# A change to a kernel

A Trainium2 kernel in Tile. Each change is traced through the code before it is run; then its result is given, and at the end why.

## The inputs

From the reference program:

~~~python
kernel_name = 'mk_decoder_preln_d1_seqx_r8_c8e0a4'
~~~

The reference program's inputs, by name, type and shape:

~~~text
x: float32 [32, 128, 128]
ctx_768: float32 [32, 128, 96]
L0_attn_Wh: float32 [128, 128]
L0_attn_bh: float32 [128]
L0_attn_Wq: float32 [128, 128]
L0_attn_bq: float32 [128]
L0_attn_Wk: float32 [128, 128]
L0_attn_bk: float32 [128]
L0_attn_Wv: float32 [128, 128]
L0_attn_bv: float32 [128]
L0_attn_beta: float32 [128]
L0_attn_ln_w: float32 [128]
L0_attn_ln_b: float32 [128]
L0_attn_Wo: float32 [128, 128]
L0_attn_bo: float32 [128]
L0_xattn_Wq: float32 [128, 1024]
L0_xattn_Wk: float32 [96, 1024]
L0_xattn_Wv: float32 [96, 1024]
L0_xattn_Wo: float32 [1024, 128]
L0_xattn_bo: float32 [128]
L0_ffn_gate_w: float32 [128, 8]
L0_ffn_sh_gate: float32 [128, 256]
L0_ffn_sh_up: float32 [128, 256]
L0_ffn_sh_down: float32 [256, 128]
L0_ffn_rt_gate: float32 [8, 128, 256]
L0_ffn_rt_up: float32 [8, 128, 256]
L0_ffn_rt_down: float32 [8, 256, 128]
~~~

## The kernel

This version passes the check below. Parts that the changes do not touch are left out, as marked.

~~~python
from contextlib import ExitStack
import concourse.bass as bass
import concourse.tile as tile
from concourse import mybir
from concourse.masks import make_identity, make_upper_triangular
from concourse._compat import with_exitstack
F32 = mybir.dt.float32
I32 = mybir.dt.int32
U32 = mybir.dt.uint32
AF = mybir.ActivationFunctionType
ALU = mybir.AluOpType
AX = mybir.AxisListType
P = 128
EPS = 1e-5
class InTurn:
    def __init__(self, tc, engine):
        self.tc, self.engine, self.on, self.last = tc, engine, False, None
    def __getattr__(self, name):
        def issue(*operands, **more):
            make = getattr(self.engine, name)
            if not self.on:
                return make(*operands, **more)
            if self.last is None:
                self.last = make(*operands, **more)
            else:
                with self.tc.issue_after(self.last.ins):
                    self.last = make(*operands, **more)
            return self.last
        return issue
@with_exitstack
def kernel_body(
    ctx: ExitStack,
    tc: tile.TileContext,
    x: bass.AP,
    enc: bass.AP,
    a_wh: bass.AP,
    a_bh: bass.AP,
    a_wq: bass.AP,
    a_bq: bass.AP,
    a_wk: bass.AP,
    a_bk: bass.AP,
    a_wv: bass.AP,
    a_bv: bass.AP,
    a_beta: bass.AP,
    a_lnw: bass.AP,
    a_lnb: bass.AP,
    a_wo: bass.AP,
    a_bo: bass.AP,
    c_wq: bass.AP,
    c_wk: bass.AP,
    c_wv: bass.AP,
    c_wo: bass.AP,
    c_bo: bass.AP,
    gate_w: bass.AP,
    sh_gate: bass.AP,
    sh_up: bass.AP,
    sh_down: bass.AP,
    rt_gate: bass.AP,
    rt_up: bass.AP,
    rt_down: bass.AP,
    out: bass.AP,
):
    nc = tc.nc
    B, S, D = x.shape
    DE = enc.shape[2]
    INNER = c_wq.shape[1]
    NE, _, FF = rt_gate.shape
    HA = 16
    DA = D // HA
    HX = 16
    DH = INNER // HX
    NJ = INNER // P
    GT = 4
    NG = B // GT
    GW = GT * S
    NC = FF // P
    CAP = B * S
    NT = B * S // P + NE - 1
    WROW = 2 * FF
    XROW = D + 4
    QSCALE = 1.0 / float(DH) ** 0.5
    const = ctx.enter_context(tc.tile_pool(name="const", bufs=1))
    small = ctx.enter_context(tc.tile_pool(name="small", bufs=4))
    ps_big = ctx.enter_context(
        tc.tile_pool(name="ps_big", bufs=1, space=bass.MemoryType.PSUM)
    )
    dram = ctx.enter_context(
        tc.tile_pool(name="dram", bufs=1, space=bass.MemoryType.DRAM)
    )
    ps_mm = ctx.enter_context(
        tc.tile_pool(name="ps_mm", bufs=6, space=bass.MemoryType.PSUM)
    )
    def big(name):
        return ps_big.tile([P, 2, 512], F32, tag="big", name=name)
    def bank(name):
        return ps_mm.tile([P, 512], F32, tag="mm", name=name)
    xg = []
    def load_x(g):
        t = const.tile([P, GT, D], F32, tag=f"x{g}", name=f"x{g}")
        nc.sync.dma_start(
            out=t, in_=x[g * GT : (g + 1) * GT].rearrange("b s d -> s b d")
        )
        xg.append(t)
    load_x(0)
    load_x(1)
    ident = const.tile([P, P], F32, tag="ident", name="ident")
# ... lines 107 to 112 stand in the diff
    make_upper_triangular(nc, before, 1.0, diag=False)
    zero8 = const.tile([P, NE], F32, tag="zero8", name="zero8")
    nc.gpsimd.memset(zero8, 0.0)
    region = const.tile([P, NE], F32, tag="region", name="region")
    for e in range(NE):
        nc.gpsimd.memset(region[:, e : e + 1], float(e * CAP))
    fill = const.tile([P, CAP // P], F32, tag="fill", name="fill")
    nc.gpsimd.iota(
        fill,
        [[P, CAP // P]],
        base=0,
        channel_multiplier=0,
        allow_small_or_imprecise_dtypes=True,
    )
    tileno = const.tile([P, NT], F32, tag="tileno", name="tileno")
    nc.gpsimd.iota(
        tileno,
        [[1, NT]],
        base=0,
        channel_multiplier=0,
        allow_small_or_imprecise_dtypes=True,
    )
    rank = const.tile([P, NE], F32, tag="rank", name="rank")
    for e in range(NE):
        nc.gpsimd.memset(rank[:, e : e + 1], float(NE - e))
    hsel = const.tile([P, HA], F32, tag="hsel", name="hsel")
    hmask = const.tile([P, D + HA], F32, tag="hmask", name="hmask")
    second_part = ctx.enter_context(ExitStack())
    pb = second_part.enter_context(tc.tile_pool(name="pb", bufs=3))
    pe = second_part.enter_context(tc.tile_pool(name="pe", bufs=2))
    pq = second_part.enter_context(tc.tile_pool(name="pq", bufs=8))
    first_part = ctx.enter_context(ExitStack())
    wa = first_part.enter_context(tc.tile_pool(name="wa", bufs=1))
    wq_a = wa.tile([P, D], F32, tag="wq_a", name="wq_a")
    wkv_a = wa.tile([P, 2 * D], F32, tag="wkv_a", name="wkv_a")
    bkv_r = wa.tile([P, 2 * D], F32, tag="bkv_r", name="bkv_r")
# ... lines 149 to 153 left out
    def column(src, name, queue):
        t = wa.tile([P, 1], F32, tag=name, name=name)
        queue.dma_start(out=t, in_=src.rearrange("(p o) -> p o", o=1))
# ... lines 157 to 159 left out
    def load_e(g):
        if g < NG:
# ... lines 162 to 167 left out
    wk_x = const.tile([DE, INNER], F32, tag="wk_x", name="wk_x")
# ... lines 169 to 180 left out
    def late_constants():
        nc.vector.tensor_reduce(
            hsel, ident.rearrange("p (i h) -> p h i", h=HA), AX.X, ALU.add
        )
        nc.vector.tensor_copy(
            hmask.rearrange("p (i h) -> p i h", h=HA),
            hsel.unsqueeze(1).to_broadcast([P, DA + 1, HA]),
        )
        nc.vector.tensor_tensor(hb_c, bh_c, beta_c, ALU.add)
    wq_x = const.tile([P, INNER], F32, tag="wq_x", name="wq_x")
    nc.sync.dma_start(out=wq_x, in_=c_wq)
    wv_x = const.tile([DE, INNER], F32, tag="wv_x", name="wv_x")
    nc.sync.dma_start(out=wv_x, in_=c_wv)
    wo_x = const.tile([P, NJ, D], F32, tag="wo_x", name="wo_x")
    nc.sync.dma_start(out=wo_x, in_=c_wo.rearrange("(j p) d -> p j d", p=P))
    bo_x = const.tile([P, D], F32, tag="bo_x", name="bo_x")
    nc.sync.dma_start(out=bo_x, in_=c_bo.partition_broadcast(P))
    load_e(1)
    for g in range(2, NG):
        load_x(g)
    gw_f = const.tile([P, NE], F32, tag="gw_f", name="gw_f")
    nc.sync.dma_start(out=gw_f, in_=gate_w)
    wg_f = const.tile([P, FF], F32, tag="wg_f", name="wg_f")
    wu_f = const.tile([P, FF], F32, tag="wu_f", name="wu_f")
    wd_f = const.tile([P, NC, D], F32, tag="wd_f", name="wd_f")
    wall = dram.tile([NE * P, WROW], F32, tag="wall", name="wall")
    NROW = NE * CAP + 8 * P
    xsort = dram.tile([NROW, XROW], F32, tag="xsort", name="xsort")
    ytok = dram.tile([B * S + 8 * P, D], F32, tag="ytok", name="ytok")
    pa = first_part.enter_context(tc.tile_pool(name="pa", bufs=2))
    def load_ffn():
        nc.sync.dma_start(out=wg_f, in_=sh_gate)
        nc.sync.dma_start(out=wu_f, in_=sh_up)
        nc.sync.dma_start(out=wd_f, in_=sh_down.rearrange("(c p) h -> p c h", p=P))
        nc.sync.dma_start(out=wall[:, 0:FF], in_=rt_gate.rearrange("e h i -> (e h) i"))
        nc.sync.dma_start(
            out=wall[:, FF : 2 * FF], in_=rt_up.rearrange("e h i -> (e h) i")
        )
    zeros = const.tile([P, 4, XROW], F32, tag="zeros", name="zeros")
    nc.gpsimd.memset(zeros, 0.0)
    nc.gpsimd.memset(zeros[:, :, D], 1.0e6)
    nobody = const.tile([P, 8], F32, tag="nobody", name="nobody")
    nc.gpsimd.iota(
        nobody,
        [[P, 8]],
        base=B * S,
# ... lines 227 to 229 left out
    tokno = const.tile([P, NG, GT], F32, tag="tokno", name="tokno")
    nc.gpsimd.iota(
        tokno,
        [[GT * S, NG], [S, GT]],
        base=0,
# ... lines 235 to 237 left out
    cleared_by = []
    def clear_sorted(g):
        n = GT * S
        first = [e * CAP + g * n for e in range(NE)]
        if g == NG - 1:
            first += range(NE * CAP, NROW, n)
        for r in first:
            ins = nc.sync.dma_start(
                out=xsort[r : r + n].rearrange("(p k) d -> p k d", p=P), in_=zeros
            )
            for put in sorted_by:
                tc.declare_no_dep(ins.ins, put.ins, reason="those rows lie in front")
            cleared_by.append(ins)
    def unordered(ins, done, why):
        for other in done:
            tc.declare_no_dep(ins.ins, other.ins, reason=why)
        done.append(ins)
    sorted_by, stored_by = [], []
    last = {}
    pe_, dve, act_, pool_ = (
        InTurn(tc, e) for e in (nc.tensor, nc.vector, nc.scalar, nc.gpsimd)
    )
    def statistics(src, name):
        stats = small.tile([P, GT, 6], F32, tag="stats", name=f"st_{name}")
        mv = small.tile([P, GT, 2], F32, tag="mv", name=f"mv_{name}")
# ... lines 263 to 265 left out
        var = small.tile([P, GT], F32, tag="var", name=f"var_{name}")
        dve.tensor_scalar(var, mv[:, :, 1], EPS, None, ALU.add)
        rstd = small.tile([P, GT], F32, tag="rstd", name=f"rstd_{name}")
        pool_.tensor_tensor(rstd, var, nhalf, ALU.pow)
        return mv, rstd
    def normalized(src, of, pool, name):
        mv, rstd = of
        xn = pool.tile([P, GT, D], F32, tag="xn", name=f"xn_{name}")
        for t in range(GT):
            dve.tensor_scalar(
# ... lines 276 to 279 left out
                ALU.subtract,
                ALU.mult,
            )
        return xn
    def transposed(src, n, rows, name):
        ps = bank(name)
        for t in range(n):
            pe_.transpose(ps[0:rows, t * P : (t + 1) * P], src[:, t, :], ident)
        return ps
    W = D + HA
    def attention(g):
        xr = xg[g]
        yield "S"
        of = statistics(xr, f"a{g}")
        yield "M"
        xn = normalized(xr, of, pa, f"a{g}")
        yield "P"
        ps = transposed(xn, GT, P, f"xnTp_a{g}")
        yield "E"
        xnT = pa.tile([P, GW], F32, tag="xnT", name=f"xnT_a{g}")
        act_.copy(xnT, ps)
        kv = pa.tile([P, GT, 2 * D + HA], F32, tag="kv", name=f"kv_a{g}")
        pool_.memset(kv[:, :, 2 * D : 2 * D + HA], 1.0)
        yield "P"
        kvps = []
        for a in range(2):
            kvp = bank(f"kvp{g}_{a}").rearrange("p (t c) -> p t c", t=2)
            for t in range(2):
                rows = slice((2 * a + t) * S, (2 * a + t + 1) * S)
# ... lines 309 to 313 left out
        pe_.matmul(qp, lhsT=wq_a, rhs=xnT, start=True, stop=True)
# ... lines 315 to 376 left out
        of = statistics(att, f"n{g}")
# ... lines 378 to 381 left out
        hp = bank(f"hp{g}")
        pe_.matmul(hp, lhsT=wh_a, rhs=xnT, start=True, stop=True)
        yield "E"
        lnT = pa.tile([P, GW], F32, tag="lnT", name=f"lnT{g}")
        act_.activation(lnT, lnp, AF.Identity, bias=lnb_c, scale=lnw_c)
        gT = pa.tile([P, GW], F32, tag="gT", name=f"gT{g}")
        dve.scalar_tensor_tensor(gT, hp, hb_c, lnT, ALU.add, ALU.mult)
        yield "P"
        op = bank(f"op{g}")
        op4 = op.rearrange("p (t c) -> p t c", t=GT)
        for t in range(GT):
            pe_.matmul(
                op4[:, t, :],
                lhsT=gT[:, t * S : (t + 1) * S],
# ... lines 396 to 399 left out
        yield "E"
        ob = pa.tile([P, GT, D], F32, tag="ob", name=f"ob{g}")
        dve.tensor_tensor(
            ob, op4, bo_a.unsqueeze(1).to_broadcast([P, GT, D]), ALU.add
        )
        dve.scalar_tensor_tensor(xr, ob, 0.0, xr, ALU.max, ALU.add)
    x3T = {}
    onehot = const.tile([P, NG, GT, NE], F32, tag="onehot", name="onehot")
    counted = {"n": region}
    steps = [(g, s, b) for g in range(NG) for s in range(2) for b in range(GT)]
    eT_of, xnT_of, qk_of = {}, {}, {}
    def encoder(g, evict):
        eT = pe.tile([DE, GW], F32, tag="eT", name=f"eT{g}")
# ... lines 413 to 415 left out
    def prologue(g):
        xr = xg[g]
        yield "S"
        of = statistics(xr, f"b{g}")
        yield "M"
        xn = normalized(xr, of, pe, f"b{g}")
        pool_.tensor_tensor(
            xr, xr, bo_x.unsqueeze(1).to_broadcast([P, GT, D]), ALU.add
        )
        yield "P"
# ... lines 426 to 428 left out
        yield "E"
        if g not in eT_of:
            eT_of[g] = pe.tile([DE, GW], F32, tag="eT", name=f"eT{g}")
            dve.tensor_copy(eT_of[g], ep[0:DE, :])
            load_e(g + 2)
        xnT_of[g] = pe.tile([P, GW], F32, tag="xnT", name=f"xnT_b{g}")
        act_.copy(xnT_of[g], xp)
    def keys(g, s, j, evict):
        cols = slice((4 * s + j) * P, (4 * s + j + 1) * P)
        t = pq.tile([P, 2, GW], F32, tag="qk", name=f"qk{g}_{s}_{j}")
        kp = bank(f"xkp{g}_{s}_{j}")
        pe_.matmul(kp, lhsT=wk_x[:, cols], rhs=eT_of[g], start=True, stop=True)
        evict(t[:, 1, :], kp)
        qk_of[g, s, j] = t
    def queries(g, s, j):
        cols = slice((4 * s + j) * P, (4 * s + j + 1) * P)
        qp = bank(f"xqp{g}_{s}_{j}")
        pe_.matmul(qp, lhsT=wq_x[:, cols], rhs=xnT_of[g], start=True, stop=True)
        act_.activation(qk_of[g, s, j][:, 0, :], qp, AF.Copy, scale=QSCALE)
    v_of, pr_of, sums_of, prT_of, oT_of = {}, {}, {}, {}, {}
    def values(k):
        g, s, b = steps[k]
        vp = bank(f"vp{k}")
        pe_.matmul(
            vp,
            lhsT=eT_of[g][:, b * S : (b + 1) * S],
            rhs=wv_x[:, s * 512 : (s + 1) * 512],
            start=True,
            stop=True,
        )
        v_of[k] = pb.tile([P, 512], F32, tag="v", name=f"v{k}")
        dve.tensor_copy(v_of[k], vp)
    def scores(k):
        g, s, b = steps[k]
        rows = slice(b * S, (b + 1) * S)
        sc = big(f"sc{k}")
        for j in range(4):
            for p in range(2):
                half = slice(p * DH, (p + 1) * DH)
                last["PE"] = pe_.matmul(
                    sc[:, p, j * P : (j + 1) * P],
                    lhsT=qk_of[g, s, j][half, 0, rows],
                    rhs=qk_of[g, s, j][half, 1, rows],
                    start=True,
                    stop=True,
                )
        nmax = small.tile([P, 8], F32, tag="nmax", name=f"nmax{k}")
        dve.tensor_reduce(
            nmax,
            sc.rearrange("p a (j k) -> p (a j) k", j=4),
            AX.X,
            ALU.max,
            negate=True,
        )
        pr = pb.tile([P, 2, 4, P], F32, tag="pr", name=f"pr{k}")
        sums = small.tile([P, 8], F32, tag="sums", name=f"sums{k}")
        for p in range(2):
            for j in range(4):
                last["ACT"] = act_.activation(
                    pr[:, p, j, :],
                    sc[:, p, j * P : (j + 1) * P],
                    AF.Exp,
                    bias=nmax[:, 4 * p + j : 4 * p + j + 1],
                    accum_out=sums[:, 4 * p + j : 4 * p + j + 1],
                )
        pr_of[k], sums_of[k] = pr, sums
    def divide(k):
        pr = pr_of[k].rearrange("p a j k -> p (a j) k")
        rs = small.tile([P, 8], F32, tag="rs", name=f"rs{k}")
        dve.reciprocal(rs, sums_of.pop(k))
        pool_.tensor_tensor(
            pr, pr, rs.unsqueeze(2).to_broadcast([P, 8, P]), ALU.mult
        )
    def turn(k):
        pr = pr_of.pop(k)
        prT = pb.tile([P, 2, 512], F32, tag="prT", name=f"prT{k}")
        dve.tensor_copy(prT[:, 0, :], transposed(pr[:, 0], 4, P, f"prTa{k}"))
        act_.copy(prT[:, 1, :], transposed(pr[:, 1], 4, P, f"prTb{k}"))
        prT_of[k] = prT
    def mix(k):
        av = bank(f"avp{k}")
        v, prT = v_of.pop(k), prT_of.pop(k)
        for j in range(4):
            for p in range(2):
                h = 2 * j + p
                pe_.matmul(
                    av[p * DH : (p + 1) * DH, j * P : (j + 1) * P],
                    lhsT=v[:, h * DH : (h + 1) * DH],
                    rhs=prT[:, p, j * P : (j + 1) * P],
                    start=True,
                    stop=True,
                )
        oT_of[k] = pb.tile([P, 4, S], F32, tag="oT", name=f"oT{k}")
        dve.tensor_copy(oT_of[k].rearrange("p j s -> p (j s)"), av)
    def project(k):
        g, s, b = steps[k]
        oT, xr = oT_of.pop(k), xg[g]
        yp = bank(f"xyp{k}")
        for j in range(4):
            pe_.matmul(
                yp[:, 0:D],
                lhsT=oT[:, j, :],
                rhs=wo_x[:, 4 * s + j, :],
                start=(j == 0),
                stop=(j == 3),
            )
        dve.tensor_tensor(xr[:, b, :], yp[:, 0:D], xr[:, b, :], ALU.add)
    def router(g):
        if g < NG - 1:
            yield "E"
            yield "E"
            yield "E"
        yield "S"
        of = statistics(xg[g], f"c{g}")
        yield "M"
        x3 = normalized(xg[g], of, pe, f"c{g}")
        yield "P"
        ps = transposed(x3, GT, P, f"x3Tp{g}")
        yield "E"
        xt = const.tile([P, GW], F32, tag=f"x3T{g}", name=f"x3T{g}")
        act_.copy(xt, ps)
        x3T[g] = xt
        yield "P"
        lp = bank(f"lp{g}")
        for t in range(GT):
            pe_.matmul(
                lp[:, t * NE : (t + 1) * NE],
                lhsT=xt[:, t * S : (t + 1) * S],
                rhs=gw_f,
                start=True,
                stop=True,
            )
        yield "E"
        lg = small.tile([P, GT, NE], F32, tag="lg", name=f"lg{g}")
        dve.tensor_copy(lg.rearrange("p t e -> p (t e)"), lp[:, 0 : GT * NE])
        top = small.tile([P, GT], F32, tag="top", name=f"top{g}")
        dve.tensor_reduce(top, lg, AX.X, ALU.max)
        eq = small.tile([P, GT, NE], F32, tag="eq", name=f"eq{g}")
        dve.tensor_tensor(
            eq, lg, top.unsqueeze(2).to_broadcast([P, GT, NE]), ALU.is_equal
        )
        rk = small.tile([P, GT, NE], F32, tag="rk", name=f"rk{g}")
        dve.tensor_tensor(
            rk, eq, rank.unsqueeze(1).to_broadcast([P, GT, NE]), ALU.mult
        )
        first = small.tile([P, GT], F32, tag="first", name=f"first{g}")
        dve.tensor_reduce(first, rk, AX.X, ALU.max)
        oh = onehot[:, g]
        dve.tensor_tensor(
# ... lines 578 to 614 stand in the diff
        score = small.tile([P, GT], F32, tag="score", name=f"score{g}")
        dve.reciprocal(score, en1)
        xs = pe.tile([P, GT, XROW], F32, tag="xs", name=f"xs{g}")
        pool_.memset(xs[:, :, D:XROW], 0.0)
        dve.tensor_copy(xs[:, :, D], tokno[:, g])
        dve.tensor_tensor(
# ... lines 621 to 626 stand in the diff
                out_offset=bass.IndirectOffsetOnAxis(ap=row[:, t : t + 1], axis=0),
                in_=xs[:, t, :],
# ... lines 629 to 634 stand in the diff
    def place(*which):
        for at in which:
            for one in list(beside):
                if one[0] == at:
                    one[0] = next(one[1], None)
                    if one[0] is None:
                        beside.remove(one)
                        if one[2] is not None:
                            begin(one[2]())
    begin(attention(0), lambda: prologue(0))
    place("S")
    late_constants()
    tick = 0
    while beside and 0 not in xnT_of:
        place("M", "P")
        if tick == 0:
            encoder(0, act_.copy)
            begin(attention(1), lambda: prologue(1))
        else:
            k = tick - 1
            keys(0, k // 4, k % 4, act_.copy)
        place("E", "S")
        tick += 1
    for k in range(tick - 1, 8):
        keys(0, k // 4, k % 4, act_.copy)
    for j in range(4):
# ... lines 661 to 941 stand in the diff
    "L0_attn_Wv", "L0_attn_bv", "L0_attn_beta", "L0_attn_ln_w", "L0_attn_ln_b",
    "L0_attn_Wo", "L0_attn_bo",
    "L0_xattn_Wq", "L0_xattn_Wk", "L0_xattn_Wv", "L0_xattn_Wo", "L0_xattn_bo",
    "L0_ffn_gate_w", "L0_ffn_sh_gate", "L0_ffn_sh_up", "L0_ffn_sh_down",
    "L0_ffn_rt_gate", "L0_ffn_rt_up", "L0_ffn_rt_down",
]
_OUTS = [((32, 128, 128), "float32")]
def kernel(**inputs):
    import numpy as _np
    import concourse.bacc as _bacc
    import concourse.tile as _tile
    from concourse import mybir as _mybir
    from concourse.bass_utils import run_bass_kernel_spmd as _run
    nc = _bacc.Bacc("TRN2", target_bir_lowering=False, num_devices=1)
    arrays, args = {}, []
    for name in _INS:
        a = _np.ascontiguousarray(inputs[name])
        arrays[f"in_{name}_dram"] = a
        args.append(nc.dram_tensor(f"in_{name}_dram", a.shape, _mybir.dt.from_np(a.dtype), kind="ExternalInput").ap())
    for i, (shape, dtype) in enumerate(_OUTS):
        dt = _mybir.dt.from_np(_np.dtype(dtype))
        args.append(nc.dram_tensor(f"out_{i}_dram", shape, dt, kind="ExternalOutput").ap())
    with _tile.TileContext(nc) as tc:
        kernel_body(tc, *args)
    r = _run(nc, [arrays], core_ids=[0])
    got = tuple(r.results[0][f"out_{i}_dram"] for i in range(len(_OUTS)))
    return got[0]
~~~

## The check

Each version is built for the chip and then run in the instruction-level simulator with its race detector on. The run must end, and the outputs must be finite and agree with the reference within bounds. A version can fail by a data race, a semaphore race, a deadlock, NaN or inf, wrong values, a read of memory that it has not written, or a refusal by the build. The simulator fills memory that was never written with NaN and refuses most reads of bytes that still belong to an earlier tile. Tile gives a tile its slot at its first write; tiles of one tag take their slots in the order in which the code first writes them, while other ready work may be reordered; a deadlock over slots is found when the kernel is built.

## Change 1, to the kernel above

~~~diff
--- before.py
+++ after.py
@@ -107,6 +107,8 @@
     make_identity(nc, ident)
     nhalf = const.tile([P, GT], F32, tag="nhalf", name="nhalf")
     nc.gpsimd.memset(nhalf, -0.5)
+    inv_e = const.tile([P, GT], F32, tag="inv_e", name="inv_e")
+    nc.gpsimd.memset(inv_e, 0.36787944117144233)
     onesP = const.tile([P, P], F32, tag="onesP", name="onesP")
     nc.gpsimd.memset(onesP, 1.0)
     before = const.tile([P, P], F32, tag="before", name="before")
@@ -578,37 +580,7 @@
             oh, rk, first.unsqueeze(2).to_broadcast([P, GT, NE]), ALU.is_equal
         )
         en = small.tile([P, GT], F32, tag="en", name=f"en{g}")
-        act_.activation(en, top, AF.Exp, scale=-1.0)
-        yield "P"
-        ohf = oh.rearrange("p t e -> p (t e)")
-        cp = bank(f"cp{g}")
-        pe_.matmul(cp[:, 0 : GT * NE], lhsT=before, rhs=ohf, start=True, stop=True)
-        pe_.matmul(
-            cp[:, GT * NE : 2 * GT * NE], lhsT=onesP, rhs=ohf, start=True, stop=True
-        )
-        yield "E"
-        base = small.tile([P, GT + 1, NE], F32, tag="base", name=f"base{g}")
-        dve.tensor_copy(base[:, 0, :], counted["n"])
-        for t in range(GT):
-            dve.tensor_tensor(
-                base[:, t + 1, :],
-                base[:, t, :],
-                cp[:, (GT + t) * NE : (GT + t + 1) * NE],
-                ALU.add,
-            )
-        counted["n"] = base[:, GT, :]
-        pos = small.tile([P, GT, NE], F32, tag="pos", name=f"pos{g}")
-        dve.tensor_tensor(
-            pos,
-            base[:, 0:GT, :],
-            cp[:, 0 : GT * NE].rearrange("p (t e) -> p t e", e=NE),
-            ALU.add,
-        )
-        dve.tensor_tensor(pos, pos, oh, ALU.mult)
-        rowno = small.tile([P, GT], F32, tag="rowno", name=f"rowno{g}")
-        dve.tensor_reduce(rowno, pos, AX.X, ALU.add)
-        row = small.tile([P, GT], U32, tag="row", name=f"row{g}")
-        dve.tensor_copy(row, rowno)
+        pool_.tensor_tensor(en, inv_e, top, ALU.pow)
         yield "M"
         en1 = small.tile([P, GT], F32, tag="en1", name=f"en1{g}")
         dve.tensor_scalar(en1, en, 1.0, None, ALU.add)
@@ -621,6 +593,36 @@
             xs[:, :, 0:D], x3, score.unsqueeze(2).to_broadcast([P, GT, D]), ALU.mult
         )
         yield "P"
+        ohf = oh.rearrange("p t e -> p (t e)")
+        cp = bank(f"cp{g}")
+        pe_.matmul(cp[:, 0 : GT * NE], lhsT=before, rhs=ohf, start=True, stop=True)
+        pe_.matmul(
+            cp[:, GT * NE : 2 * GT * NE], lhsT=onesP, rhs=ohf, start=True, stop=True
+        )
+        yield "E"
+        base = small.tile([P, GT + 1, NE], F32, tag="base", name=f"base{g}")
+        dve.tensor_copy(base[:, 0, :], counted["n"])
+        for t in range(GT):
+            dve.tensor_tensor(
+                base[:, t + 1, :],
+                base[:, t, :],
+                cp[:, (GT + t) * NE : (GT + t + 1) * NE],
+                ALU.add,
+            )
+        counted["n"] = base[:, GT, :]
+        pos = small.tile([P, GT, NE], F32, tag="pos", name=f"pos{g}")
+        dve.tensor_tensor(
+            pos,
+            base[:, 0:GT, :],
+            cp[:, 0 : GT * NE].rearrange("p (t e) -> p t e", e=NE),
+            ALU.add,
+        )
+        dve.tensor_tensor(pos, pos, oh, ALU.mult)
+        rowno = small.tile([P, GT], F32, tag="rowno", name=f"rowno{g}")
+        dve.tensor_reduce(rowno, pos, AX.X, ALU.add)
+        row = small.tile([P, GT], U32, tag="row", name=f"row{g}")
+        dve.tensor_copy(row, rowno)
+        yield "P"
         for t in range(GT):
             put = pool_.indirect_dma_start(
                 out=xsort,
@@ -629,6 +631,196 @@
                 in_offset=None,
             )
             unordered(put, sorted_by, "every token has a row of its own")
+    def plan():
+        n = small.tile([P, NE], F32, tag="n", name="n_all")
+        dve.tensor_tensor(n, counted["n"], region, ALU.subtract)
+        more = const.tile([P, NE, CAP // P], F32, tag="more", name="more")
+        dve.tensor_tensor(
+            more,
+            n.unsqueeze(2).to_broadcast([P, NE, CAP // P]),
+            fill.unsqueeze(1).to_broadcast([P, NE, CAP // P]),
+            ALU.is_gt,
+        )
+        need = small.tile([P, NE], F32, tag="need", name="need")
+        dve.tensor_reduce(need, more, AX.X, ALU.add)
+        cum = small.tile([P, NE], F32, tag="cum", name="cum")
+        dve.tensor_tensor_scan(cum, need, zero8, 0.0, ALU.add, ALU.add)
+        past = const.tile([P, NT, NE - 1], F32, tag="past", name="past")
+        dve.tensor_tensor(
+            past,
+            cum[:, 0 : NE - 1].unsqueeze(1).to_broadcast([P, NT, NE - 1]),
+            tileno.unsqueeze(2).to_broadcast([P, NT, NE - 1]),
+            ALU.is_le,
+        )
+        which = small.tile([P, NT], F32, tag="which", name="which")
+        dve.tensor_reduce(which, past, AX.X, ALU.add)
+        dve.tensor_tensor(
+            past,
+            past,
+            need[:, 0 : NE - 1].unsqueeze(1).to_broadcast([P, NT, NE - 1]),
+            ALU.mult,
+        )
+        gone = small.tile([P, NT], F32, tag="gone", name="gone")
+        dve.tensor_reduce(gone, past, AX.X, ALU.add)
+        dve.tensor_tensor(gone, tileno, gone, ALU.subtract)
+        table = const.tile([P, NT, 2], I32, tag="table", name="table")
+        dve.tensor_scalar(table[:, :, 1], which, float(P), None, ALU.mult)
+        experts = const.tile([P, NT], I32, tag="experts", name="experts")
+        dve.tensor_scalar(which, which, float(CAP // P), None, ALU.mult)
+        dve.tensor_tensor(gone, gone, which, ALU.add)
+        dve.tensor_scalar(table[:, :, 0], gone, float(P), None, ALU.mult)
+        dve.tensor_copy(experts, table[:, :, 1])
+        return table, experts
+    act_of = {}
+    def hidden(g, c):
+        cols = slice(c * P, (c + 1) * P)
+        gate, up = bank(f"gate{g}_{c}"), bank(f"up{g}_{c}")
+        pe_.matmul(gate, lhsT=wg_f[:, cols], rhs=x3T[g], start=True, stop=True)
+        pe_.matmul(up, lhsT=wu_f[:, cols], rhs=x3T[g], start=True, stop=True)
+        yield
+        if c == 0:
+            act_of[g] = pools["g"].tile([P, NC, GW], F32, tag="act", name=f"act{g}")
+        sl = pools["g"].tile([P, GW], F32, tag="sl", name=f"sl{g}_{c}")
+        act_.activation(sl, gate, AF.Silu)
+        dve.tensor_tensor(act_of[g][:, c, :], sl, up, ALU.mult)
+    def down(g):
+        y = bank(f"yp{g}").rearrange("p (t c) -> p t c", t=GT)
+        for t in range(GT):
+            for c in range(NC):
+                pe_.matmul(
+                    y[:, t, :],
+                    lhsT=act_of[g][:, c, t * S : (t + 1) * S],
+                    rhs=wd_f[:, c, :],
+                    start=(c == 0),
+                    stop=(c == NC - 1),
+                )
+        yield
+        dve.tensor_tensor(xg[g], y, xg[g], ALU.add)
+    def shared(groups):
+        pieces = []
+        for g in groups:
+            of = [(g, hidden(g, c)) for c in range(NC)]
+            pieces.append(of[0])
+            if g != groups[0]:
+                pieces.append((g - 1, down(g - 1)))
+            pieces += of[1:]
+        return pieces + [(groups[-1], down(groups[-1]))]
+    pieces, begun = [], []
+    def products():
+        g, piece = pieces.pop(0)
+        if g not in [other for other, _ in pieces]:
+            while g in [other for other, _ in begun]:
+                finish()
+        begun.append((g, piece))
+        next(piece)
+    def finish():
+        if begun:
+            next(begun.pop(0)[1], None)
+    def numbers(ap, engine):
+        _, got = nc.values_load_multi_w_load_instructions(
+            ap,
+            [engine],
+            min_val=0,
+            max_val=NROW - P,
+            skip_runtime_bounds_check_because="the plan keeps within the regions",
+        )
+        return got
+    def expert_of(w):
+        return nc.s_assert_within(
+            w,
+            0,
+            (NE - 1) * P,
+            skip_runtime_bounds_check_because="the plan counts experts",
+        )
+    def fetch(i):
+        n = min(TOGETHER, NT - i)
+        at = numbers(table[0:1, i : i + n, :], mybir.EngineType.SP)
+        wts, xts = [], []
+        for k in range(n):
+            wt = pools["w"].tile([P, WROW], F32, tag="wt", name=f"wt{i + k}")
+            w = expert_of(at[2 * k + 1])
+            nc.sync.dma_start(out=wt, in_=wall[bass.ds(w, P), :])
+            wts.append(wt)
+        for k in range(n):
+            xt = pools["w"].tile([P, XROW], F32, tag="xt", name=f"xt{i + k}")
+            get = nc.sync.dma_start(out=xt, in_=xsort[bass.ds(at[2 * k], P), :])
+            for put in cleared_by + sorted_by:
+                tc.add_manual_dep(
+                    get.ins,
+                    put.ins.name,
+                    mybir.DependencyInfo(
+                        mybir.DependencyClass.Sync, mybir.DependencyReason.DATA
+                    ),
+                    reason="the tile's tokens",
+                )
+            xts.append(xt)
+        fetched.extend(zip(wts, xts))
+    def routed(i, wt, xt):
+        tp = bank(f"tp{i}")
+        pe_.transpose(tp[:, 0:P], xt[:, 0:D], ident)
+        xT = pools["c"].tile([P, P], F32, tag="xT", name=f"xT{i}")
+        act_.copy(xT, tp[:, 0:P])
+        yield
+        yield
+        gu = bank(f"rgu{i}").rearrange("p (k t) -> p k t", t=P)
+        for k in range(2 * NC):
+            pe_.matmul(
+                gu[:, k, :],
+                lhsT=wt[:, k * P : (k + 1) * P],
+                rhs=xT,
+                start=True,
+                stop=True,
+            )
+        sl = pools["c"].tile([P, NC, P], F32, tag="rsl", name=f"rsl{i}")
+        act_.activation(sl, gu[:, 0:NC, :], AF.Silu)
+        act = pools["c"].tile([P, NC, P], F32, tag="ract", name=f"ract{i}")
+        dve.tensor_tensor(act, sl, gu[:, NC : 2 * NC, :], ALU.mult)
+        yield
+        yield
+        yp = bank(f"ryp{i}")
+        for c in range(NC):
+            pe_.matmul(
+                yp[:, 0:D],
+                lhsT=act[:, c, :],
+                rhs=pools["down"][:, c].rearrange("p e d -> p (e d)")[:, bass.ds(down_of[i], D)],
+                start=(c == 0),
+                stop=(c == NC - 1),
+            )
+        yt = pools["c"].tile([P, D], F32, tag="yt", name=f"yt{i}", bufs=8)
+        dve.tensor_copy(yt, yp[:, 0:D])
+        at = rows[:, i : i + 1]
+        dve.tensor_tensor(
+            at, xt[:, D : D + 1], nobody[:, i % 8 : i % 8 + 1], ALU.min
+        )
+        put = pool_.indirect_dma_start(
+            out=ytok,
+            out_offset=bass.IndirectOffsetOnAxis(ap=at, axis=0),
+            in_=yt,
+            in_offset=None,
+        )
+        unordered(put, stored_by, "every token is in one tile")
+    def gather(g, queue):
+        yg = pools["w"].tile([P, WROW], F32, tag="wt", name=f"yg{g}")[:, 0 : GT * D]
+        yg = yg.rearrange("p (t d) -> p t d", t=GT)
+        get = queue.dma_start(
+            out=yg,
+            in_=ytok[g * GW : (g + 1) * GW].rearrange("(b s) d -> s b d", s=S),
+        )
+        for put in stored_by:
+            tc.add_manual_dep(
+                get.ins,
+                put.ins.name,
+                mybir.DependencyInfo(
+                    mybir.DependencyClass.Sync, mybir.DependencyReason.DATA
+                ),
+                reason="the group's tokens",
+            )
+        return yg
+    def store(g, queue):
+        queue.dma_start(
+            out=out[g * GT : (g + 1) * GT].rearrange("b s d -> s b d"), in_=xg[g]
+        )
+    pools = {}
     beside = []
     def begin(work, then=None):
         beside.append([next(work), work, then])
@@ -661,281 +853,142 @@
         queries(0, 0, j)
     for engine in (pe_, dve, act_, pool_):
         engine.on = True
-    for i in range(len(steps) + 3):
+    for i in range(len(steps)):
         place("E")
-        if 1 <= i <= len(steps):
+        if i >= 1:
             divide(i - 1)
         if i + GT < len(steps):
             if steps[i + GT] not in qk_of:
                 keys(*steps[i + GT], dve.tensor_copy)
             queries(*steps[i + GT])
         place("S")
-        if 0 <= i - 2 < len(steps):
+        if i >= 2:
             mix(i - 2)
-        if i < len(steps):
-            scores(i)
-        if 0 <= i - 3:
+        scores(i)
+        if i >= 3:
             project(i - 3)
             if i % 8 == 2:
                 begin(router(steps[i - 3][0]))
         place("M")
-        if 0 <= i - 1 < len(steps):
+        if i >= 1:
             turn(i - 1)
-        if i < len(steps):
-            values(i)
+        values(i)
         place("P")
         if i % 8 == 3:
-            if i < len(steps):
-                clear_sorted(i // 8)
+            clear_sorted(i // 8)
             g = i // 8 + 2
             if g < NG:
                 begin(attention(g), lambda g=g: prologue(g))
         if i == 12:
             load_ffn()
-    while beside:
-        place("E", "S", "M", "P")
-    for engine in (pe_, dve, act_, pool_):
-        engine.on = False
-    first_part.close()
-    pd = ctx.enter_context(tc.tile_pool(name="pd", bufs=1, side="right"))
-    wdr = pd.tile([P, NC, NE, D], F32, tag="wdr", name="wdr")
-    for c in range(NC):
-        nc.sync.dma_start(
-            out=wdr[:, c],
-            in_=rt_down[:, c * P : (c + 1) * P, :].rearrange("e p d -> p e d"),
-        )
-    pg = ctx.enter_context(tc.tile_pool(name="pg", bufs=2, side="right"))
-    pc = ctx.enter_context(tc.tile_pool(name="pc", bufs=4, side="right"))
+        if i == len(steps) - 4:
+            first_part.close()
+            pools["g"] = ctx.enter_context(tc.tile_pool(name="pg", bufs=2, side="right"))
+            pools["c"] = ctx.enter_context(tc.tile_pool(name="pc", bufs=4, side="right"))
+            pd = ctx.enter_context(tc.tile_pool(name="pd", bufs=1, side="right"))
+            pools["down"] = pd.tile([P, NC, NE, D], F32, tag="wdr", name="wdr")
+            for c in range(NC):
+                nc.sync.dma_start(
+                    out=pools["down"][:, c],
+                    in_=rt_down[:, c * P : (c + 1) * P, :].rearrange("e p d -> p e d"),
+                )
+    HEAD = NG - 3
+    pieces += shared(range(HEAD))
+    n = len(steps)
+    place("E")
+    divide(n - 1)
+    place("S")
+    project(n - 3)
+    products()
+    mix(n - 2)
+    place("M")
+    finish()
+    turn(n - 1)
+    place("P")
+    products()
+    place("E")
+    finish()
+    mix(n - 1)
+    project(n - 2)
+    project(n - 1)
+    begin(router(NG - 1))
+    products()
+    products()
+    place("S")
+    finish()
+    place("M")
+    finish()
+    place("P")
+    products()
+    place("E")
+    place("P")
+    finish()
+    products()
+    place("E", "M")
+    place("P")
+    finish()
+    products()
+    place("E", "P")
+    assert not beside
+    table, experts = plan()
     second_part.close()
-    pw = ctx.enter_context(tc.tile_pool(name="pw", bufs=20, reuse_waits="tile"))
-    def plan():
-        n = small.tile([P, NE], F32, tag="n", name="n_all")
-        nc.vector.tensor_tensor(n, counted["n"], region, ALU.subtract)
-        more = const.tile([P, NE, CAP // P], F32, tag="more", name="more")
-        nc.vector.tensor_tensor(
-            more,
-            n.unsqueeze(2).to_broadcast([P, NE, CAP // P]),
-            fill.unsqueeze(1).to_broadcast([P, NE, CAP // P]),
-            ALU.is_gt,
-        )
-        need = small.tile([P, NE], F32, tag="need", name="need")
-        nc.vector.tensor_reduce(need, more, AX.X, ALU.add)
-        cum = small.tile([P, NE], F32, tag="cum", name="cum")
-        nc.vector.tensor_tensor_scan(cum, need, zero8, 0.0, ALU.add, ALU.add)
-        past = const.tile([P, NT, NE - 1], F32, tag="past", name="past")
-        nc.vector.tensor_tensor(
-            past,
-            cum[:, 0 : NE - 1].unsqueeze(1).to_broadcast([P, NT, NE - 1]),
-            tileno.unsqueeze(2).to_broadcast([P, NT, NE - 1]),
-            ALU.is_le,
-        )
-        which = small.tile([P, NT], F32, tag="which", name="which")
-        nc.vector.tensor_reduce(which, past, AX.X, ALU.add)
-        nc.vector.tensor_tensor(
-            past,
-            past,
-            need[:, 0 : NE - 1].unsqueeze(1).to_broadcast([P, NT, NE - 1]),
-            ALU.mult,
-        )
-        gone = small.tile([P, NT], F32, tag="gone", name="gone")
-        nc.vector.tensor_reduce(gone, past, AX.X, ALU.add)
-        nc.vector.tensor_tensor(gone, tileno, gone, ALU.subtract)
-        table = const.tile([P, NT, 2], I32, tag="table", name="table")
-        nc.vector.tensor_scalar(table[:, :, 1], which, float(P), None, ALU.mult)
-        experts = const.tile([P, NT], I32, tag="experts", name="experts")
-        nc.vector.tensor_scalar(which, which, float(CAP // P), None, ALU.mult)
-        nc.vector.tensor_tensor(gone, gone, which, ALU.add)
-        nc.vector.tensor_scalar(table[:, :, 0], gone, float(P), None, ALU.mult)
-        nc.vector.tensor_copy(experts, table[:, :, 1])
-        return table, experts
-    def shared(g):
-        act = pg.tile([P, NC, GW], F32, tag="act", name=f"act{g}")
-        for c in range(NC):
-            cols = slice(c * P, (c + 1) * P)
-            gate, up = bank(f"gate{g}_{c}"), bank(f"up{g}_{c}")
-            nc.tensor.matmul(
-                gate, lhsT=wg_f[:, cols], rhs=x3T[g], start=True, stop=True
-            )
-            nc.tensor.matmul(up, lhsT=wu_f[:, cols], rhs=x3T[g], start=True, stop=True)
-            sl = pg.tile([P, GW], F32, tag="sl", name=f"sl{g}_{c}")
-            nc.scalar.activation(sl, gate, AF.Silu)
-            last["act"] = nc.vector.tensor_tensor(
-                act[:, c, :], sl, up, ALU.mult
-            )
-        yield
-        xr = xg[g]
-        y = bank(f"yp{g}").rearrange("p (t c) -> p t c", t=GT)
-        for t in range(GT):
-            for c in range(NC):
-                last["tile"] = nc.tensor.matmul(
-                    y[:, t, :],
-                    lhsT=act[:, c, t * S : (t + 1) * S],
-                    rhs=wd_f[:, c, :],
-                    start=(c == 0),
-                    stop=(c == NC - 1),
-                )
-        yield
-        nc.vector.tensor_tensor(xr, y, xr, ALU.add)
-    def numbers(ap, engine):
-        _, got = nc.values_load_multi_w_load_instructions(
-            ap,
-            [engine],
-            min_val=0,
-            max_val=NROW - P,
-            skip_runtime_bounds_check_because="the plan keeps within the regions",
-        )
-        return got
-    def expert_of(w):
-        return nc.s_assert_within(
-            w,
-            0,
-            (NE - 1) * P,
-            skip_runtime_bounds_check_because="the plan counts experts",
-        )
-    def fetch(i):
-        n = min(TOGETHER, NT - i)
-        at = numbers(table[0:1, i : i + n, :], mybir.EngineType.SP)
-        wts, xts = [], []
-        for k in range(n):
-            wt = pw.tile([P, WROW], F32, tag="wt", name=f"wt{i + k}")
-            w = expert_of(at[2 * k + 1])
-            nc.sync.dma_start(out=wt, in_=wall[bass.ds(w, P), :])
-            wts.append(wt)
-        for k in range(n):
-            xt = pw.tile([P, XROW], F32, tag="xt", name=f"xt{i + k}")
-            get = nc.sync.dma_start(out=xt, in_=xsort[bass.ds(at[2 * k], P), :])
-            for put in cleared_by + sorted_by:
-                tc.add_manual_dep(
-                    get.ins,
-                    put.ins.name,
-                    mybir.DependencyInfo(
-                        mybir.DependencyClass.Sync, mybir.DependencyReason.DATA
-                    ),
-                    reason="the tile's tokens",
-                )
-            xts.append(xt)
-        fetched.extend(zip(wts, xts))
-    def in_turn(product, *operands, **more):
-        with tc.issue_after(last["tile"].ins):
-            last["tile"] = product(*operands, **more)
-    def routed(i, wt, xt):
-        tp = bank(f"tp{i}")
-        in_turn(nc.tensor.transpose, tp[:, 0:P], xt[:, 0:D], ident)
-        xT = pc.tile([P, P], F32, tag="xT", name=f"xT{i}")
-        nc.scalar.copy(xT, tp[:, 0:P])
-        yield
-        yield
-        gu = bank(f"rgu{i}").rearrange("p (k t) -> p k t", t=P)
-        for k in range(2 * NC):
-            in_turn(
-                nc.tensor.matmul,
-                gu[:, k, :],
-                lhsT=wt[:, k * P : (k + 1) * P],
-                rhs=xT,
-                start=True,
-                stop=True,
-            )
-        sl = pc.tile([P, NC, P], F32, tag="rsl", name=f"rsl{i}")
-        nc.scalar.activation(sl, gu[:, 0:NC, :], AF.Silu)
-        act = pc.tile([P, NC, P], F32, tag="ract", name=f"ract{i}")
-        nc.vector.tensor_tensor(act, sl, gu[:, NC : 2 * NC, :], ALU.mult)
-        yield
-        yield
-        if i % EXPERTS == 0:
-            down_of.extend(
-                expert_of(w)
-                for w in numbers(experts[0:1, i : i + EXPERTS], mybir.EngineType.PE)
-            )
-        yp = bank(f"ryp{i}")
-        for c in range(NC):
-            in_turn(
-                nc.tensor.matmul,
-                yp[:, 0:D],
-                lhsT=act[:, c, :],
-                rhs=wdr[:, c].rearrange("p e d -> p (e d)")[:, bass.ds(down_of[i], D)],
-                start=(c == 0),
-                stop=(c == NC - 1),
-            )
-        yt = pc.tile([P, D], F32, tag="yt", name=f"yt{i}", bufs=8)
-        nc.vector.tensor_copy(yt, yp[:, 0:D])
-        at = rows[:, i : i + 1]
-        nc.vector.tensor_tensor(
-            at, xt[:, D : D + 1], nobody[:, i % 8 : i % 8 + 1], ALU.min
-        )
-        put = nc.gpsimd.indirect_dma_start(
-            out=ytok,
-            out_offset=bass.IndirectOffsetOnAxis(ap=at, axis=0),
-            in_=yt,
-            in_offset=None,
-        )
-        unordered(put, stored_by, "every token is in one tile")
-    def gather(g):
-        yg = pw.tile([P, WROW], F32, tag="wt", name=f"yg{g}")[:, 0 : GT * D]
-        yg = yg.rearrange("p (t d) -> p t d", t=GT)
-        get = nc.sync.dma_start(
-            out=yg,
-            in_=ytok[g * GW : (g + 1) * GW].rearrange("(b s) d -> s b d", s=S),
-        )
-        for put in stored_by:
-            tc.add_manual_dep(
-                get.ins,
-                put.ins.name,
-                mybir.DependencyInfo(
-                    mybir.DependencyClass.Sync, mybir.DependencyReason.DATA
-                ),
-                reason="the group's tokens",
-            )
-        return yg
-    def store(g):
-        nc.sync.dma_start(
-            out=out[g * GT : (g + 1) * GT].rearrange("b s d -> s b d"), in_=xg[g]
-        )
-    def run(jobs, every=1):
-        going, waiting, tick = [], list(jobs), 0
-        while going or waiting:
-            if waiting and tick % every == 0:
-                going.append(waiting.pop(0)())
-            for r in list(going):
-                if next(r, r) is r:
-                    going.remove(r)
-            tick += 1
-    table, experts = plan()
+    pools["w"] = ctx.enter_context(tc.tile_pool(name="pw", bufs=20, reuse_waits="tile"))
     rows = const.tile([P, NT], U32, tag="rows", name="rows")
     TOGETHER = 3
-    EXPERTS = 13
     AHEAD = 18
-    HEAD = NG - 3
-    fetched, down_of = [], []
+    fetched = []
     while len(fetched) < AHEAD:
         fetch(len(fetched))
-    def routed_next(i):
-        if i % TOGETHER == 0 and len(fetched) < NT:
-            fetch(len(fetched))
-        return routed(i, *fetched[i])
-    with tc.issue_after(last["PE"].ins), tc.issue_after(last["ACT"].ins):
-        run([lambda g=g: shared(g) for g in range(HEAD)])
-    run([lambda i=i: routed_next(i) for i in range(NT)])
-    tail = list(range(HEAD, NG))
-    got = {g: gather(g) for g in range(NG)}
-    ending = [shared(g) for g in tail]
-    with tc.issue_after(last["tile"].ins):
-        next(ending[0])
-        next(ending[1])
-        next(ending[0])
-        next(ending[2])
-        next(ending[1])
-        next(ending[2])
-    for g in range(HEAD):
-        nc.gpsimd.tensor_tensor(xg[g], xg[g], got[g], ALU.add)
-        store(g)
-    done = tc.issue_after(last["act"].ins)
-    done.__enter__()
-    for g in tail:
-        nc.vector.tensor_tensor(xg[g], xg[g], got[g], ALU.add)
-    for g, part in zip(tail, ending):
-        next(part, None)
-        store(g)
-    done.__exit__(None, None, None)
+    while pieces:
+        products()
+        finish()
+    finish()
+    EXPERTS = 13
+    down_of = []
+    going = []
+    for i in range(NT + 5):
+        if i < NT:
+            if i % TOGETHER == 0 and len(fetched) < NT:
+                fetch(len(fetched))
+            going.append(routed(i, *fetched[i]))
+        if i % EXPERTS == 0 and i < NT:
+            with tc.issue_after(pe_.last.ins):
+                some = numbers(experts[0:1, i : i + EXPERTS], mybir.EngineType.PE)
+            down_of.extend(expert_of(w) for w in some)
+        for one in list(going):
+            if next(one, one) is one:
+                going.remove(one)
+    assert not going
+    pieces += shared(range(HEAD, NG))
+    products()
+    products()
+    finish()
+    got = {g: gather(g, nc.sync) for g in range(4)}
+    products()
+    finish()
+    got |= {g: gather(g, act_) for g in (4, 5)}
+    products()
+    finish()
+    got |= {g: gather(g, act_) for g in (6, 7)}
+    def added(g, engine):
+        engine.tensor_tensor(xg[g], xg[g], got[g], ALU.add)
+    for g in range(4):
+        added(g, pool_)
+        store(g, nc.sync)
+    while len(pieces) > 1:
+        products()
+        finish()
+    products()
+    added(4, dve)
+    store(4, nc.sync)
+    added(5, dve)
+    store(5, act_)
+    added(7, dve)
+    finish()
+    added(6, dve)
+    store(6, nc.sync)
+    finish()
+    store(7, act_)
 _INS = [
     "x", "ctx_768",
     "L0_attn_Wh", "L0_attn_bh", "L0_attn_Wq", "L0_attn_bq", "L0_attn_Wk", "L0_attn_bk",
~~~

### Trace

1. Hunks in order.
 - A new const tile `inv_e` [P, GT], memset on GpSimd.
 - The router drops the `AF.Exp` for `pool_.tensor_tensor(en, inv_e, top, ALU.pow)`, and the cp/base/pos/row block moves after the `xs` block.
 - `plan`, `numbers`, `fetch`, `routed`, `gather` and `store` move up and use the InTurn wrappers; `shared` becomes a list of pieces driven by `products()`/`finish()`.
 - The step loop runs 64 trips instead of 67. `first_part.close()` and the right-side pools (pg, pc, pd) move to i == 60.
 - The tail is hand written, the routed loop is inlined with an earlier `down_of` load, and the ending mixes gathers and stores on two queues.

2. `inv_e`. It is filled before any router and holds 1/e, so pow gives exp(-top). The operand order agrees with `tensor_tensor(rstd, var, nhalf, ALU.pow)`, base first. All operands are SBUF [P, 4] fp32; the Trainium skill, on PSUM, forbids GpSimd only PSUM operands, and `top` is a small tile. The base is positive, so no NaN arises here. The growth is a few tens of bytes per partition.

3. Router order. Do names exist before use? `xs` needs `x3`, `score` and `tokno`; `row` is now made after `xs` but before the put loop. `oh` sits in `onehot`, and the chain `counted["n"]` still advances once per group. For g=0, begun at i=10: E at 11, 12, 13; S, M, P at 13; x3T at E14; logits at P14; `en` at E15; `xs` at M15; `cp` at P15; rows at E16; puts at P16. `clear_sorted(0)` and `(1)` came at i=3 and 11, and group 0's rows lie in the first 512 of each region. `clear_sorted(2)` at i=19 is declared independent and clears rows 1024 upward. For g=6, begun at 58: rows come at the first tail E and puts at the first tail P, after clear 7 at i=59. Order holds.

4. Does closing `first_part` at i=60 cut off attention(7)? It begins at i=43. `queries(*steps[i + GT])` at i=52 reads `xnT_of[7]`, which the prologue, started only when attention ends, sets. A later end would raise a KeyError, and that line is common to the passing version. So `wa`/`pa` have their last use before 60. The right-side pools still coexist with `second_part`, as in the old close order; the sum changes only by `inv_e`.

5. Step work lost by shortening the loop? Old trips 64 to 66 gave divide 63, mix 62, project 61, turn 63; then mix 63, project 62; then project 63 and router(7). The tail has divide(63), project(61), mix(62), turn(63), mix(63), project(62), project(63), `begin(router(NG - 1))`. Every dictionary pop meets its entry. Router(7) starts at "S", then S, M, P, E, P, E with M, P, E with P: the calls match exactly, so `assert not beside` holds and all 32 puts exist before `fetch`.

6. Pieces. With a bank of 512 columns split into 2·NC blocks of 128, NC is 2. `shared(range(5))` gives h0c0, h0c1, h1c0, d0, h1c1, h2c0, d1, h2c1, h3c0, d2, h3c1, h4c0, d3, h4c1, d4. Could a down read `act` before both halves? d0 is the fourth product; h0c1 was finished after the second. d1 comes seventh, with h1c1 already finished. For d2, the queue is [h3c0] and h2c1 is done. For d4, `while g in [...]` forces h4c1 to finish. `act` has two buffers: act2 is first written when h2c0 finishes, after d0's products. The last `finish()` empties `begun`.

7. PSUM slots: 8 banks, two for "big" and six for "mm". In the tail the order runs xyp62, xyp63, gate1_0, up1_0, yp0, x3Tp7, gate1_1, up1_1, lp7, gate2_0, up2_0, cp7, yp1. lp7 takes the slot six back, gate1_0, finished by then in code; yp1 takes gate1_1, finished after lp7. No tile waits for an access that comes after it in code behind an in-turn chain. Same-bank engine pairs follow tracked tile accesses.

8. Does routing read `down_of` in time? NT is 32+7=39. Loads come at ticks 0, 13 and 26 and each tile's down product at tick i+4; tile 13 reads it at tick 17. The `issue_after(pe_.last.ins)` edge points backward, and the matmul consumes the returned value. About 17 register values can overlap rather than 13; the Trainium skill does not say how many an engine has. Each generator ends on its fifth next, the last at tick 42 of 0..43, so `assert not going` holds.

9. Fetch slots. Tick 0 fetches 18 to 20, and tile 20 wants tile 0's slots, last read at tick 4. That DMA waits on SP; tile 0's compute needs nothing behind it on SP. No cycle. `xT` and `ract` keep three live of four.

10. Ending. Pieces h5c0, h5c1, h6c0, d5, h6c1, h7c0, d6, h7c1, d7. After four products and the finishes, `begun` is [d5]; the while loop leaves d7 alone with h7c1 pending, which `products()` finishes first. `added(7)` precedes d7's addition on VectorE, and both update `xg[7]` before `store(7)`. d6 finished before `added(6)`. Could a gather on ACT race a scatter? The DMA page in the Trainium skill says queue sharing orders nothing and completion must be waited for; `gather` adds a Sync dependency on every put of `stored_by`, complete at 39. ACT blocking there waits only on earlier routed work.

11. Forecast. The riskiest new accesses are the ACT-queue gathers of `ytok`, closed by the `for put in stored_by` dependencies, and the earlier pool close, closed by the queries at i=52. The unresolved point is register pressure on PE, which no printed line makes a fault. The code points to a pass.

Verdict before the run: it passes the check (chance of passing: 85 in 100).

### Result

The version passed the check.

## Why change 1 passed

A near version read memory that it had not written, or went out of bounds:

~~~text
RuntimeError: Attempt to read data for sbuf tensor act4_6460 (id: 998) accessed memory that's potentially conflicting with
  - act2_6196 (line 682, id: 942)
~~~

From that version to this one:

~~~diff
--- before.py
+++ after.py
@@ -700,16 +700,21 @@
         pieces = []
         for g in groups:
-            first, *others = [hidden(g, c) for c in range(NC)]
-            pieces.append(first)
+            of = [(g, hidden(g, c)) for c in range(NC)]
+            pieces.append(of[0])
             if g != groups[0]:
-                pieces.append(down(g - 1))
-            pieces += others
-        return pieces + [down(groups[-1])]
+                pieces.append((g - 1, down(g - 1)))
+            pieces += of[1:]
+        return pieces + [(groups[-1], down(groups[-1]))]
     pieces, begun = [], []
     def products():
-        begun.append(pieces.pop(0))
-        next(begun[-1])
+        g, piece = pieces.pop(0)
+        if g not in [other for other, _ in pieces]:
+            while g in [other for other, _ in begun]:
+                finish()
+        begun.append((g, piece))
+        next(piece)
     def finish():
-        next(begun.pop(0), None)
+        if begun:
+            next(begun.pop(0)[1], None)
     def numbers(ap, engine):
         _, got = nc.values_load_multi_w_load_instructions(
~~~

The weakest place is the hand-counted interleaving of products and evictions. `hidden` writes `act_of[g][:, c, :]` only after its `yield`, while `down` reads both halves in its first part, before its own `yield`.

In the loop `while pieces:`, `products()` and `finish()` alternate until d4, the fifteenth piece, comes up with `begun` = [h4c1]. No piece of group 4 then remains in `pieces`, so `while g in [other for other, _ in begun]:` runs `finish()` and writes the second half of act4 before `next(piece)` issues d4's matmuls. The same lines finish h7c1 before d7 in the ending; d0 to d3, d5 and d6 find their halves already written.

The near version's `products()` lacked that loop. Its d4 matmuls came first in code order, so no write of that half preceded the read. With `bufs=2`, act4 takes act2's slot: the first half was written by h4c0, and the second still held act2's bytes. The message names act4 as the reader and act2 as the owner. By the counts d7 would have had the same fault (not run).

The deciding rule, that most reads of bytes still belonging to an earlier tile are refused, this one included, comes from the check's text and the message; the order of the calls comes from the code.

The trace in hindsight. The forecast was right. Step 6 decided it: it found that `while g in [...]` forces h4c1 to finish before d4, and step 10 repeats this for h7c1 and d7. Step 11 ranked the `ytok` gathers and the pool close as riskier.

Step 6 is false in "The last `finish()` empties `begun`": d4's guard finishes h4c1, the loop's own `finish()` then finishes d4, so `begun` is already empty and the last call passes through `if begun`.

The bank order of step 7, the 17 values and ticks 17 and 42 of step 8, and the router ticks of step 3 recount correctly. The pass settles step 8's register doubt for the build and simulator only; a chip run is not run. Step 4 rests on printed lines: `place` starts prologue(7) only after attention(7) has ended, and `queries` at i=52 needs the `xnT_of[7]` that prologue sets last.

Two steps are loose without harm. Step 1 says that all the moved functions use the InTurn wrappers, but `numbers` and `fetch` still call `nc` directly. Step 9's three live tiles are a safe overcount: `going` is walked oldest first, so in code order at most two `xT` and two `ract` tiles are live.

To carry over. When work is split into generators that issue products first and write their results later, replay the queue to its last pieces and check that every slice a consumer reads was written in code order before its first read, especially in a tile that reuses a slot.
